# A change to a kernel

A Trainium2 kernel in raw Bass. Each change is traced through the code before it is run; then its result is given, and at the end why.

## The inputs

From the reference program:

~~~python
kernel_name = 'mk_metaformer_d1_conv_nhwc1024_r4_d81d26'
~~~

The reference program's inputs, by name, type and shape:

~~~text
x: float32 [1, 64, 32, 256]
L0_conv_pairs: float32 [1, 32, 32, 32]
L0_conv_ln_m_g: float32 [64]
L0_conv_ln_m_b: float32 [64]
L0_conv_ln_p_g: float32 [32]
L0_conv_ln_p_b: float32 [32]
L0_conv_Wq: float32 [64, 64]
L0_conv_Wk: float32 [64, 64]
L0_conv_Wv: float32 [64, 64]
L0_conv_Wg: float32 [64, 64]
L0_conv_bg: float32 [64]
L0_conv_Wb: float32 [32, 8]
L0_conv_Wo: float32 [64, 64]
L0_conv_bo: float32 [64]
L0_ffn_router_w: float32 [256, 8]
L0_ffn_router_b: float32 [8]
L0_ffn_gate_w: float32 [8, 256, 512]
L0_ffn_gate_b: float32 [8, 512]
L0_ffn_up_w: float32 [8, 256, 512]
L0_ffn_up_b: float32 [8, 512]
L0_ffn_down_w: float32 [8, 512, 256]
L0_ffn_down_b: float32 [8, 256]
~~~

## The kernel

This version passes the check below. Parts that the changes do not touch are left out, as marked.

~~~python
import concourse.bass as bass
from concourse import mybir
from contextlib import ExitStack
D_MODEL = 64
N_SEQ = 32
L_COL = 256
HEADS = 8
D_HEAD = D_MODEL // HEADS
P_DIM = 32
EXPERTS = 8
FF = 512
P = 128
N_HALF = N_SEQ // 2
QUADS = N_HALF // 4
L_HALF = L_COL // 2
GROUP = 4
CHUNK = 16
PAIR = 2 * CHUNK
PAIRS = L_COL // PAIR
TOK = CHUNK * N_SEQ
VCOL = D_HEAD + 1
Q_SCALE = float(D_HEAD) ** -0.5
TOKENS = D_MODEL * N_SEQ
TILES = TOKENS // P
TOP_K = 2
SLOTS = P
BLOCKS = (TOKENS * TOP_K + EXPERTS * (SLOTS - 1)) // SLOTS
BODY = (BLOCKS - 3) // 4
W_EXP = 2 * 2 * FF + (FF // P) * L_COL
W_PIECE = W_EXP // 3
ASSIGN = TILES * TOP_K
PIECES = 4
PIECE = ASSIGN // PIECES
EPS_COL = 1e-6
EPS_TOK = 1e-5
def build(nc, x, pairs, ln_m_g, ln_m_b, ln_p_g, ln_p_b, Wq, Wk, Wv, Wg, bg, Wb, Wo, bo,
          router_w, router_b, gate_w, gate_b, up_w, up_b, down_w, down_b, out):
    fp32, fp16, i32 = mybir.dt.float32, mybir.dt.float16, mybir.dt.int32
    ALU, ACT, AX = mybir.AluOpType, mybir.ActivationFunctionType, mybir.AxisListType
    ctx = ExitStack()
    with ctx:
        def sb(name, shape, dt=fp32):
            return ctx.enter_context(nc.sbuf_tensor(name, shape, dt))
        def sem(name):
            return ctx.enter_context(nc.semaphore(name))
# ... lines 46 to 66 left out
        bias_t = sb("bias_t", [64, 2 * P], fp16)
        pick = sb("pick", [64, P], fp16)
        head_mask = sb("head_mask", [P, GROUP])
        kb_head = sb("kb_head", [P, GROUP])
# ... lines 71 to 78 left out
        before = k_lo[:, 384:512]
        banks = ctx.enter_context(nc.psum_tensor("bank", [P, 8, 512], fp32))
        bank = [banks[:, i, :] for i in range(8)]
# ... lines 82 to 117 left out
        g_col, b_col, bo_col, bg_col, qb_col, kb_col, vb_col, gb_col = (small[:, 144 + i:145 + i] for i in range(8))
        v_tile = [v_t[:, i, :].rearrange("p (t h b c) -> p t h b c", t=8, h=HEADS, b=GROUP) for i in range(2)]
        N_TABLES = 11
        N_CONST, N_PAR, N_CENTER, N_ONES, N_PREP = 10, 18, 7, 2 + 2 * 4, 1 + 1 + 1 + 1 + 2
# ... lines 122 to 124 left out
        rw_sb = small[:, 192:208].rearrange("p (c e) -> p c e", c=2)
# ... lines 126 to 136 left out
        ws_flat = w_stage[:].rearrange("p k w -> p (k w)")
        def two(flat, at, size, dt=None, parts=None):
            out2 = []
            for i in range(2):
                t = flat[:, at + size * i:at + size * (i + 1)]
                t = t.bitcast(dt) if dt else t
                out2.append(t.rearrange("p (c t) -> p c t", c=parts) if parts else t)
            return out2
# ... lines 145 to 192 left out
        def steps(eng, signal):
            count = [0]
            def step(ins):
                ins.then_inc(signal, 1)
                count[0] += 1
                eng.wait_ge(signal, count[0])
                return count[0]
            return step
        names = """
            const_p const_v z_in0 z_in1 dve_step x_in0 x_in1 x_in2 x_in3 par_in pairs_in pair_par_in r_in
            w_in0 w_in1 w_in2 w_prep ones_ready pair_v pool_pair root_out table_loaded
            stats_ready mean_ready negm_ready xcol_dve xcol_act cen_ready sq_ready sum_ready pair_stats
            ztok_ready zhi_ready zlo_pool zlo_dve ztr_ready zst_act zst_dve
            pe_prep pe_bias vec_copied bias_copied
            q_ps k_ps v_ps g_ps s_ps av_ps at_ps wo_ps
            q_ready k_ready max_ready sub_ready exp_ready et_ready v_ready
            rden_ready norm_ready gate_ready gate_one gated_ready x1_ready w_hi_done w_hi_pool w_lo_done
            rw_ready rt_ps rt_sb logit_ps lt_ready lt_ps rs_ready xn_act xn_pool rows_out x1_out
            route_p sel_ready route_ps shift_ready prob_ready den_ready wfirst_ready w_ready
            block_ready values_pool place_ready tab_ps tables_ready bias_rows up_rows zero_ready pad_out
# ... lines 213 to 215 left out
        token_rows = nc.dram_tensor("token_rows", (TOKENS, L_COL), fp32, kind="Internal").ap()
# ... lines 217 to 219 left out
        def _(sp):
# ... lines 221 to 224 left out
            for h in range(2):
# ... lines 226 to 230 left out
                sp.dma_start(wo_half[rows, :], Wo).then_inc(s["par_in"], 16)
            sp.dma_start(rw_sb, router_w.rearrange("(c p) e -> p c e", p=P)).then_inc(s["r_in"], 16)
            sp.dma_start(rb_row, router_b.partition_broadcast(P)).then_inc(s["r_in"], 16)
            def load_weights(e):
                parts = (gate_w[e].rearrange("(c p) i -> p c i", p=P), up_w[e].rearrange("(c p) i -> p c i", p=P),
                         down_w[e].rearrange("(c p) l -> p c l", p=P))
                for k in range(3):
                    if e >= 1:
                        if k < 2:
                            sp.wait_ge(s["w_hi_done"], 2 * (e - 1) + k + 1)
                        sp.wait_ge(s["w_lo_done"], 3 * (e - 1) + k + 1)
                    c = 2 if k < 2 else 4
                    sp.dma_start(w_stage[:, k, :].rearrange("p (c i) -> p c i", c=c),
                                 parts[k]).then_inc(s[f"w_in{k}"], 16)
            def copy_tokens(j):
                if j == 4:
                    sp.wait_ge(s["zst_dve"], 1 + QUADS)
                if j >= 4:
                    sp.wait_ge(s["g_ps"], j - 1)
                sp.dma_start(z_pair[j % 2], z_flat[:, PAIR * N_SEQ * j:PAIR * N_SEQ * (j + 1)])\
                    .then_inc(s[f"z_in{j % 2}"], 16)
            load_weights(0)
            sp.wait_ge(s["zst_act"], QUADS - 1)
            sp.wait_ge(s["zst_dve"], 1)
            copy_tokens(2)
            copy_tokens(3)
# ... lines 257 to 296 left out
        def _(pool):
            const = steps(pool, s["const_p"])
            def eye(t):
                const(pool.memset(t, 0.0))
                const(pool.affine_select(out=t, in_=t, compare_op=ALU.not_equal, fill=1.0, base=0,
                                         pattern=[[-1, t.shape[1]]], channel_multiplier=1))
# ... lines 303 to 321 left out
            for t in v_tile:
                for u in range(4):
                    ones(pool.memset(t[32 * u:32 * u + 32, :, :, u, D_HEAD], 1.0))
            pool.wait_ge(s["pair_v"], 1)
            pair(pool.tensor_tensor(pr[0], pr[0], rstd_b, ALU.mult))
            def prepare_weights():
                pool.wait_ge(s["par_in"], 16 * N_PAR)
                prep(pool.tensor_scalar(w_fold, w_raw, g_col, None, ALU.mult))
            def split_weights():
                prep(pool.tensor_tensor(w_lo[0:64, :], w_fold[0:64, :], w_hi[0:64, :], ALU.subtract))
                for b in range(2):
                    rows = slice(64 * b, 64 * b + 64)
                    prep(pool.tensor_scalar(wo_half2[rows, b, :], wo_half[rows, :], 0.5, None, ALU.mult))
# ... lines 335 to 341 left out
            def gate_plus_one(j):
                pool.wait_ge(s["gate_ready"], j + 1)
                pool.tensor_scalar(gate[:, j % 2, :], gate[:, j % 2, :], 1.0, None, ALU.add).then_inc(s["gate_one"], 1)
            def weights_low(e, pieces):
                for k in pieces:
                    pool.wait_ge(s["w_hi_done"], 2 * e + k + 1)
                    hi = w_exp[:, bass.ds(e * 2 * W_EXP + k * W_PIECE, W_PIECE)]
                    lo = w_exp[:, bass.ds(e * 2 * W_EXP + W_EXP + k * W_PIECE, W_PIECE)]
                    pool.tensor_tensor(lo, w_stage[:, k, :], hi, ALU.subtract).then_inc(s["w_lo_done"], 1)
            def weights_split(e):
                k = 2
                pool.wait_ge(s[f"w_in{k}"], 16 * (e + 1))
                pool.tensor_copy(w_exp[:, bass.ds(e * 2 * W_EXP + k * W_PIECE, W_PIECE)], w_stage[:, k, :])\
                    .then_inc(s["w_hi_pool"], 1)
                pool.wait_ge(s["w_hi_pool"], e + 1)
                hi = w_exp[:, bass.ds(e * 2 * W_EXP + k * W_PIECE, W_PIECE)]
                lo = w_exp[:, bass.ds(e * 2 * W_EXP + W_EXP + k * W_PIECE, W_PIECE)]
                pool.tensor_tensor(lo, w_stage[:, k, :], hi, ALU.subtract).then_inc(s["w_lo_done"], 1)
            def pool_step(j):
                if j == 0:
                    gate_plus_one(0)
                weights_low(j, [0])
                if j + 1 < PAIRS:
                    gate_plus_one(j + 1)
                weights_low(j, [1])
                weights_split(j)
# ... lines 368 to 371 left out
            def table(ins):
                ins.then_inc(s["route_p"], 1)
                n_r[0] += 1
                pool.wait_ge(s["route_p"], n_r[0])
# ... lines 376 to 394 left out
            pool.wait_ge(s["prob_ready"], 1)
            pool.tensor_scalar(r_den, r_exp, 1.0, None, ALU.add).then_inc(s["den_ready"], 1)
            weight = steps(pool, s["w_ready"])
            pool.wait_ge(s["wfirst_ready"], 1)
# ... lines 399 to 402 left out
            for piece in range(PIECES):
                if piece == PIECES // 2:
                    pool.tensor_tensor(r_values[:, TILES:, 0:BLOCKS], r_block[:, TILES:, :],
                                       tid_f.unsqueeze(2).broadcast_to([P, TILES, BLOCKS]), ALU.mult)                        .then_inc(s["values_pool"], 1)
                cols = slice(PIECE * piece, PIECE * (piece + 1))
                for part, w in ((1, r_wh), (2, r_wl)):
# ... lines 409 to 415 left out
            def gather(b):
                if b >= 2:
                    pool.wait_ge(s["xt_ps"], b - 1)
                pool.indirect_dma_start(xg[b % 2], None, token_rows,
                                        bass.IndirectOffsetOnAxis(t_gather[:, b:b + 1], 0))\
                    .then_inc(s[f"x_got{b % 2}"], 16)
            def scatter(b):
                landed = [pool.value_load(t_landed[i][0:1, b:b + 1], min_val=16, max_val=8 * BLOCKS + 8)
                          for i in range(2)] if b >= 2 else []
                pool.wait_ge(s["y_ready"], b + 1)
                if b == 1:
                    pool.wait_ge(s["y_landed0"], 16)
                for i in range(len(landed)):
                    pool.wait_ge(s[f"y_landed{i}"], landed[i])
                pool.indirect_dma_start(out, bass.IndirectOffsetOnAxis(t_scatter[:, b:b + 1], 0), yw[b % 2], None,
                                        compute_op=ALU.add).then_inc(s[f"y_landed{b % 2}"], 16)
            for b in range(3):
                gather(b)
# ... lines 434 to 440 left out
        def _(pe):
            def keep_warm(count, free_bank=bank[7]):
                for _ in range(count):
                    pe.matmul(free_bank[:], ident_h[:], ones_h[:].unsqueeze(1).broadcast_to([P, 4, P]),
                              start=True, stop=True)
            def fold_vectors():
                pe.wait_ge(s["par_in"], 16 * N_PAR)
                for h in range(2):
                    for k in range(4):
                        pe.matmul(bank[7][64 * h:64 * h + 64, k:k + 1], w_raw[0:64, 64 * k:64 * k + 64],
                                  b_col[0:64, :], start=True, stop=True)
                pe.wait_ge(s["r_in"], 32)
                for c in range(2):
                    mm = pe.matmul(bank[7][:, 8:16], minus_mean, rw_sb[:, c, :], start=(c == 0), stop=(c == 1))
                mm.then_inc(s["pe_prep"], 1)
            def pair_bias():
                pe.wait_ge(s["pair_v"], 2)
                pe.wait_ge(s["pair_par_in"], 12 * 16)
                for i in range(N_SEQ):
                    rows = slice(32 * (i // 8), 32 * (i // 8) + 32)
                    out_v = bank[6][rows, 0:64].rearrange("p (h i) -> p h i", i=8)
                    mm = pe.matmul(out_v[:, :, i % 8], pr[1][rows, i % 8, :], wb_sb[rows, :], start=True, stop=True)
                mm.then_inc(s["pe_bias"], 1)
            def centre(k):
                h, q = stages[k]
                if k < QUADS:
                    pe.wait_ge(s["xcol_act"] if q == 1 else s["xcol_dve"], {0: 4, 2: 8, 1: 4, 3: 10}[q])
                    if q == 3:
                        pe.wait_ge(s["xcol_act"], 6)
                if k == QUADS + 2:
                    pe.wait_ge(s["bias_copied"], 8)
                if k == QUADS + 3:
                    pe.wait_ge(s["vec_copied"], 1)
                for i in range(4):
                    mm = pe.matmul(bank[k][:, P * i:P * i + P], x_col[q][i][:, L_HALF * h:L_HALF * h + L_HALF],
                                   center, start=True, stop=True)
                mm.then_inc(s["cen_ready"], 1)
            def stack_tokens(k):
                pe.wait_ge(s["zlo_dve"] if k % 2 else s["zlo_pool"], k // 2 + 1)
                if k >= QUADS:
                    pe.wait_ge(s["ztok_ready"], 2 * QUADS)
                if k >= QUADS + 2:
                    pe.wait_ge(s["zst_dve"], k - QUADS)
                dst = stacked[k].bitcast(fp16)
                for t in range(8):
                    mm = pe.transpose(dst[:, P * t:P * t + P], z_parts[k][:, t, :, :].rearrange("p s d -> p (s d)"),
                                      ident_h[:])
                mm.then_inc(s["ztr_ready"], 1)
            pe.wait_ge(s["const_p"], N_CONST)
            pe.wait_ge(s["const_v"], N_CENTER)
            pair_bias()
            fold_vectors()
            for k in range(2 * QUADS):
                centre(k)
            for k in range(QUADS):
                stack_tokens(k)
            def tokens_of(j, par):
                return z_flat[:, PAIR * N_SEQ * j:PAIR * N_SEQ * (j + 1)] if isinstance(j, int) else z_pair[par]
            def project(j, z, first=False):
                if first:
                    pe.wait_ge(s["w_prep"], N_PREP)
                    pe.wait_ge(s["zst_act"], QUADS - 1)
                    pe.wait_ge(s["zst_dve"], 1)
                else:
                    pe.wait_ge(s["v_ready"], GROUP * j)
                    pe.wait_ge(s["gate_ready"], j)
                for k, ready in ((0, "q_ps"), (1, "k_ps")):
                    for w, st in ((w_hi, True), (w_lo, False)):
                        for c in range(2):
                            mm = pe.matmul(bank[k if first else 4 + k][64 * c:64 * c + 64, :],
                                           w[:, 64 * k:64 * k + 64],
                                           z[:, TOK * c:TOK * c + TOK], start=st, stop=not st)
                    mm.then_inc(s[ready], 1)
            def values(j, z):
                pe.wait_ge(s["q_ready"], j + 1)
                for t in range(8):
                    for w, st in ((w_hi, True), (w_lo, False)):
                        mm = pe.matmul(bank[4][:, D_MODEL * t:D_MODEL * t + D_MODEL],
                                       z[:, P * t:P * t + P], w[:, 128:192], start=st, stop=not st)
                mm.then_inc(s["v_ps"], 1)
            def gates(j, z):
                pe.wait_ge(s["k_ready"], GROUP * (j + 1))
                for w, st in ((w_hi, True), (w_lo, False)):
                    for c in range(2):
                        mm = pe.matmul(bank[5][64 * c:64 * c + 64, :], w[:, 192:256],
                                       z[:, TOK * c:TOK * c + TOK]
                                       .rearrange("p (q u n) -> p u q n", q=4, u=4), start=st, stop=not st)
                mm.then_inc(s["g_ps"], 1)
            def scores(j, par, first=False):
                pe.wait_ge(s["k_ready"], GROUP * (j + 1))
                if not first:
                    pe.wait_ge(s["sub_ready"], 2 * j)
                for c in range(2):
                    for g in range(2):
                        pe.matmul(bank[2 * c + g], pick[:],
                                  bias_t[:, P * g:P * g + P].unsqueeze(1).broadcast_to([64, 4, P]),
                                  start=True, stop=False, skip_group_check=True)
                for q in range(4):
                    for u in range(4):
                        i = 4 * q + u
                        for c in range(2):
                            for g in range(2):
                                r0 = 64 * c + 32 * g
                                mm = pe.matmul(bank[2 * c + g][32 * u:32 * u + 32, P * q:P * q + P],
                                               q_sb[par][r0:r0 + 32, 32 * i:32 * i + 32],
                                               k_exp[r0:r0 + 32, :, 32 * i:32 * i + 32],
                                               start=False, stop=True, skip_group_check=True)
                mm.then_inc(s["s_ps"], 1)
            def attend(j, c, par, first=False):
                pe.wait_ge(s["et_ready"], 2 * j + c + 1)
                if c == 0:
                    pe.wait_ge(s["v_ready"], GROUP * (j + 1))
                if not (first and c == 0):
                    pe.wait_ge(s["norm_ready"], 2 * j + c)
                av = bank[6][:, 0:4 * HEADS * VCOL].rearrange("p (u h v) -> p u h v", u=4, h=HEADS)
                for h in range(HEADS):
                    for q in range(4):
                        mm = pe.matmul(av[32 * q:32 * q + 32, :, h, :],
                                       e_t[:, c, h // 4, P * q + 32 * (h % 4):P * q + 32 * (h % 4) + 32],
                                       v_tile[par][:, 4 * c + q, h, :, :], start=True, stop=True)
                mm.then_inc(s["av_ps"], 1)
            def turn_result(j):
                pe.wait_ge(s["norm_ready"], 2 * (j + 1))
                pe.wait_ge(s["x1_ready"], 1 + j)
                for u in range(4):
                    mm = pe.transpose(bank[7][:, P * u:P * u + P], att_n[:, u, :, :].rearrange("p c v -> p (c v)"),
                                      ident[:])
                mm.then_inc(s["at_ps"], 1)
            def project_out(j):
                pe.wait_ge(s["gated_ready"], j + 1)
                turned = att_t[:].rearrange("p (u q h n) -> p h q u n", u=4, q=4, h=2)
                for c in range(2):
                    for h in range(2):
                        mm = pe.matmul(bank[7][64 * h:64 * h + 64, 256 * c:256 * c + 256], wo_half2[:, c, :],
                                       turned[:, h], start=True, stop=True)
                mm.then_inc(s["wo_ps"], 1)
            def pe_step(j, par, first=False):
                z = tokens_of(j + 1, 1 - par)
                if not isinstance(j, int):
                    pe.wait_ge(s[f"z_in{1 - par}"], 8 * (j + 1) if par else 8 * j)
                project(j + 1, z)
                if not first:
                    turn_result(j - 1)
                values(j + 1, z)
                if not first:
                    project_out(j - 1)
                attend(j, 0, par, first=first)
                scores(j + 1, 1 - par)
                gates(j + 1, z)
                attend(j, 1, par)
            z = tokens_of(0, 0)
            project(0, z, first=True)
            pe.wait_ge(s["ztok_ready"], 2 * QUADS)
            values(0, z)
            for k in range(QUADS, 2 * QUADS):
                stack_tokens(k)
            scores(0, 0, first=True)
            gates(0, z)
            pe_step(0, 0, first=True)
            with pe.Fori(0, PAIRS // 2 - 1) as i:
                pe_step(2 * i + 1, 1)
                pe_step(2 * i + 2, 0)
            def router_tokens(c, k):
                if c == 1:
                    pe.wait_ge(s["rt_sb"], k + 1)
                for t in range(4):
                    mm = pe.transpose(bank[k][:, P * t:P * t + P], x_rows[:, 4 * k + t, P * c:P * c + P], ident[:])
                mm.then_inc(s["rt_ps"], 1)
            def router_logits(c, k):
                pe.wait_ge(s["rt_sb"], 4 * c + k + 1)
                mm = pe.matmul(bank[4][32 * k:32 * k + 32, :], rw_pad[:, c, :], x_t[c][k], start=(c == 0),
                               stop=(c == 1), skip_group_check=True)
                if c == 1 and k == 3:
                    mm.then_inc(s["logit_ps"], 1)
# ... lines 615 to 661 left out
            GU = [[bank[0], bank[1]], [bank[2], bank[3]]]
            XT, HT, YB = bank[4], bank[5], bank[6]
            expert_reg = [pe.alloc_register(f"pe_expert{i}") for i in range(2)]
            def load_expert(b, par):
                pe.reg_load(expert_reg[par], t_expert[0:1, bass.ds(b, 1)])
            def weights_of(par):
                return pe.snap(expert_reg[par], min_val=0, max_val=EXPERTS - 1) * (2 * W_EXP)
            def tokens_in(turn, par, first=False):
                b = 2 * turn + par
                pe.wait_ge(s[f"x_got{par}"], 16 * (turn + 1))
                if not first:
                    pe.wait_ge(s["xl_ready"], b)
                for c in range(2):
                    mm = pe.transpose(XT[:, P * c:P * c + P], xg[par][:, P * c:P * c + P], ident[:])
                mm.then_inc(s["xt_ps"], 1)
            def hidden(b, par, k, e, first=False):
                if k == 0:
                    pe.wait_ge(s["xl_ready"], b + 1)
                if not first:
                    pe.wait_ge(s["gadd_ready"] if k == 0 else s["uadd_ready"], b - 1)
                n = 0
                for xs, w in ((x_hi, 0), (x_hi, 1), (x_lo, 0)):
# ... lines 684 to 689 left out
            def hidden_turned(b, par, first=False):
                pe.wait_ge(s["h_ready"], b + 1)
                if not first:
                    pe.wait_ge(s["hl_ready"], b)
                for c in range(4):
                    mm = pe.transpose(HT[:, P * c:P * c + P], h_sb[par][:, P * c:P * c + P], ident[:])
                mm.then_inc(s["ht_ps"], 1)
# ... lines 697 to 741 left out
        def _(act):
# ... lines 743 to 745 left out
            for i in range(4):
                rows = slice(32 * i, 32 * i + 32)
                act.dma_start(pair_g[rows, :], ln_p_g.rearrange("(c a) -> c a", a=1)).then_inc(s["pair_par_in"], 16)
                act.dma_start(pair_b[rows, :], ln_p_b.rearrange("(c a) -> c a", a=1)).then_inc(s["pair_par_in"], 16)
                act.dma_start(wb_sb[rows, :], Wb).then_inc(s["pair_par_in"], 16)
            act.wait_ge(s["pair_stats"], 16)
            act.wait_ge(s["const_v"], N_CENTER)
# ... lines 753 to 756 left out
            for n in (4, 5, 6, 7, 14, 15):
                act.activation(x_col[n // 4][n % 4], x_rows[:, n, :], ACT.Identity, bias=neg_mean[:, n:n + 1],
                               scale=rs_col[:, n:n + 1]).then_inc(s["xcol_act"], 1)
            def squared(k):
                act.wait_ge(s["cen_ready"], k + 1)
                if k >= QUADS:
                    act.wait_ge(s["sum_ready"], k - QUADS + 1)
                act.activation(squares[k % QUADS], bank[k], ACT.Square, scale=1.0 / 8).then_inc(s["sq_ready"], 1)
            def token_roots(h):
                act.wait_ge(s["sum_ready"], QUADS * (h + 1))
                act.activation(sd_all[h], sum_tok[h], ACT.Sqrt, bias=eps_tok).then_inc(s["root_out"], 1)
            def high_parts(k):
                act.wait_ge(s["ztok_ready"], k + 1)
                act.activation(z_parts[k][:, :, 0, :], z_tok[k].rearrange("p (t d) -> p t d", t=8),
                               ACT.Copy).then_inc(s["zhi_ready"], 1)
            def stack_out(k):
                h, q = stages[k]
                act.wait_ge(s["ztr_ready"], k + 1)
                act.activation(z_stack_v[:, h, :, :, 4 * q:4 * q + 4],
                               stacked[k].bitcast(fp16).rearrange("p (i h l) -> p l h i", i=4, h=2),
                               ACT.Copy).then_inc(s["zst_act"], 1)
            for k in range(QUADS):
                squared(k)
            token_roots(0)
            for k in range(QUADS, 2 * QUADS):
                squared(k)
            for k in range(QUADS):
                high_parts(k)
            for k in range(QUADS - 1):
                stack_out(k)
            def values_out(j):
                act.wait_ge(s["v_ps"], j + 1)
                if j == 0:
                    act.wait_ge(s["ones_ready"], N_ONES)
                if j >= 2:
                    act.wait_ge(s["av_ps"], 2 * (j - 1))
                for u in range(GROUP):
                    rows = slice(32 * u, 32 * u + 32)
                    act.activation(v_tile[j % 2][rows, :, :, u, 0:D_HEAD],
                                   bank[4][rows, :].rearrange("p (t h c) -> p t h c", t=8, h=HEADS),
                                   ACT.Copy).then_inc(s["v_ready"], 1)
            def gate_tanh(j):
                act.wait_ge(s["g_ps"], j + 1)
                if j >= 2:
                    act.wait_ge(s["gated_ready"], j - 1)
                act.activation(gate[:, j % 2, :], bank[5], ACT.Tanh, bias=gb_col, scale=0.5)\
                    .then_inc(s["gate_ready"], 1)
            def queries_out(j):
                act.wait_ge(s["q_ps"], j + 1)
                if j >= 2:
                    act.wait_ge(s["s_ps"], j - 1)
                act.activation(q_sb[j % 2], bank[4 if j else 0], ACT.Identity, bias=qb_col, scale=Q_SCALE)\
                    .then_inc(s["q_ready"], 1)
            def keys_out(j):
                act.wait_ge(s["k_ps"], j + 1)
                if j >= 1:
                    act.wait_ge(s["s_ps"], j)
                for h in range(GROUP):
                    act.activation(k_exp[:, h, :], bank[5 if j else 1], ACT.Identity, bias=kb_head[:, h:h + 1],
                                   scale=head_mask[:, h:h + 1]).then_inc(s["k_ready"], 1)
            def exps(j, c):
                act.wait_ge(s["sub_ready"], 2 * j + c + 1)
                act.activation(s_exp[:, c, :, :], s_exp[:, c, :, :], ACT.Exp).then_inc(s["exp_ready"], 1)
            def weights_high(e, k):
                act.wait_ge(s[f"w_in{k}"], 16 * (e + 1))
                act.activation(w_exp[:, bass.ds(e * 2 * W_EXP + k * W_PIECE, W_PIECE)], w_stage[:, k, :],
                               ACT.Copy).then_inc(s["w_hi_done"], 1)
            def act_step(j):
                more = j + 1 < PAIRS
                if more:
                    queries_out(j + 1)
                exps(j, 0)
                if more:
                    keys_out(j + 1)
                exps(j, 1)
                weights_high(j, 0)
                if more:
                    values_out(j + 1)
                    gate_tanh(j + 1)
                weights_high(j, 1)
            token_roots(1)
            queries_out(0)
            keys_out(0)
            for k in range(QUADS, 2 * QUADS):
                high_parts(k)
            values_out(0)
            gate_tanh(0)
            for j in range(PAIRS):
                act_step(j)
            def tokens_out(c, k):
                act.wait_ge(s["rt_ps"], 4 * c + k + 1)
                act.activation(x_t[c][k], bank[k][:], ACT.Copy).then_inc(s["rt_sb"], 1)
            tokens_out(0, 0)
            tokens_out(0, 1)
            tokens_out(0, 2)
            tokens_out(0, 3)
            def normalised(n):
                act.activation(xn[:, n, :], x_rows[:, n, :], ACT.Identity, bias=neg_mean[:, n:n + 1],
                               scale=rs_col[:, n:n + 1]).then_inc(s["xn_act"], 1)
# ... lines 856 to 862 left out
            act.wait_ge(s["logit_ps"], 1)
            act.activation(logit_t, bank[4][:], ACT.Copy).then_inc(s["lt_ready"], 1)
            act.wait_ge(s["rs_ready"], 1)
            for n in range(TILES - 4):
# ... lines 867 to 870 left out
            def tokens_high(b, par, first=False):
                act.wait_ge(s["xt_ps"], b + 1)
                if not first:
                    act.wait_ge(s["gu_ps"], 2 * (b - 1))
                act.activation(x_hi[par], bank[4][:, 0:L_COL].rearrange("p (c t) -> p c t", c=2),
                               ACT.Copy).then_inc(s["xh_ready"], 1)
            def silu(b, par, first=False):
                act.wait_ge(s["gadd_ready"], b + 1)
                if not first:
                    act.wait_ge(s["h_ready"], b - 1)
                act.activation(g_silu[par], g_sum[par], ACT.Silu).then_inc(s["silu_ready"], 1)
            def hidden_high(b, par, first=False):
                act.wait_ge(s["ht_ps"], b + 1)
                act.activation(h_hi[par], bank[5][:].rearrange("p (c t) -> p c t", c=4),
                               ACT.Copy).then_inc(s["hh_ready"], 1)
            def weigh(b, par, first=False):
                act.wait_ge(s["yadd_ready"], b + 1)
                if b >= 2:
                    act.wait_ge(s[f"y_landed{b % 2}"], 16 * (b // 2))
                act.activation(yw[par], y_sum[par], ACT.Copy, scale=t_weight[:, bass.ds(b, 1)])\
                    .then_inc(s["y_ready"], 1)
            def act_block(b, par, first=False, more=2):
                hidden_high(b, par, first=first)
                if more >= 1:
                    silu(b + 1, 1 - par, first=first)
                if more >= 2:
                    tokens_high(b + 2, par)
                weigh(b, par, first=first)
# ... lines 899 to 907 left out
        def _(dve):
            step = steps(dve, s["dve_step"])
            n_v = [0]
            def const(ins):
                ins.then_inc(s["const_v"], 1)
                n_v[0] += 1
            def rsqrt(k, y, v, eps, sd, t, ready):
                dve.wait_ge(s["root_out"], k + 1)
                step(dve.reciprocal(y, sd))
                step(dve.scalar_tensor_tensor(out=t, in0=v, scalar=eps, in1=y, op0=ALU.add, op1=ALU.mult))
                step(dve.scalar_tensor_tensor(out=t, in0=t, scalar=-0.5, in1=y, op0=ALU.mult, op1=ALU.mult))
                last = dve.scalar_tensor_tensor(out=y, in0=t, scalar=1.5, in1=y, op0=ALU.add, op1=ALU.mult)
                if ready:
                    last.then_inc(ready, 1)
                else:
                    step(last)
# ... lines 924 to 945 left out
            def statistics(rows, done):
                for n in rows:
                    dve.bn_stats(bn[:, n, :], x_rows[:, n, :]).then_inc(s["stats_ready"], 1)
                dve.wait_ge(s["stats_ready"], done + len(rows))
                for n in rows:
                    dve.bn_aggr(mv[:, n, :], bn[:, n, :]).then_inc(s["mean_ready"], 1)
# ... lines 952 to 957 left out
            step(dve.transpose(pr[1].rearrange("p i c -> p (i c)"), pr[0].rearrange("p i c -> p (i c)")))
            dve.wait_ge(s["pair_par_in"], 12 * 16)
            dve.tensor_scalar(pr[1], pr[1], pair_g, pair_b, ALU.mult, ALU.add).then_inc(s["pair_v"], 1)
            rsqrt(1, rs_col, mv[:, :, 1], EPS_COL, sd_col, tmp_col, None)
            dve.scalar_tensor_tensor(out=neg_mean, in0=mv[:, :, 0], scalar=-1.0, in1=rs_col, op0=ALU.mult,
                                     op1=ALU.mult).then_inc(s["negm_ready"], 1)
            def columns(q, count=4):
                for i in range(count):
                    n = 4 * q + i
                    dve.tensor_scalar(x_col[q][i], x_rows[:, n, :], mv[:, n, 0:1], rs_col[:, n:n + 1],
                                      ALU.subtract, ALU.mult).then_inc(s["xcol_dve"], 1)
            columns(0)
            columns(2)
            columns(3, 2)
            dve.wait_ge(s["pe_bias"], 1)
            bias_v = [bias_t[32 * i:32 * i + 32, :].rearrange("p (h i) -> p h i", i=N_SEQ) for i in range(2)]
            for i in range(4):
                rows, cols = slice(32 * i, 32 * i + 32), slice(8 * i, 8 * i + 8)
                dve.tensor_copy(bias_v[0][:, :, cols], bank[6][rows, 0:64].rearrange("p (h i) -> p h i", i=8))\
                    .then_inc(s["bias_copied"], 1)
            dve.wait_ge(s["bias_copied"], 4)
            for i in range(4):
                rows, cols = slice(32 * i, 32 * i + 32), slice(8 * i, 8 * i + 8)
                dve.tensor_tensor(bias_v[1][:, :, cols], bank[6][rows, 0:64].rearrange("p (h i) -> p h i", i=8),
                                  bias_v[0][:, :, cols], ALU.subtract).then_inc(s["bias_copied"], 1)
            dve.wait_ge(s["pe_prep"], 1)
            step(dve.tensor_scalar(qb_col, bank[7][:, 0:1], Q_SCALE, None, ALU.mult))
            step(dve.tensor_copy(kb_col, bank[7][:, 1:2]))
            step(dve.tensor_scalar(kb_head[:], head_mask[:], kb_col, None, ALU.mult))
            step(dve.tensor_copy(vb_col, bank[7][:, 2:3]))
            step(dve.tensor_scalar(gb_col, bank[7][:, 3:4], bg_col, 0.5, ALU.add, ALU.mult))
            dve.tensor_tensor(rw_sb, rw_sb, bank[7][:, 8:16].unsqueeze(1).broadcast_to([P, 2, EXPERTS]),
                              ALU.add).then_inc(s["vec_copied"], 1)
            def token_sums(h):
                for k in range(QUADS * h, QUADS * (h + 1)):
                    dve.wait_ge(s["sq_ready"], k + 1)
                    dve.tensor_reduce(sum_tok[h][:, 8 * (k % QUADS):8 * (k % QUADS) + 8],
                                      squares[k % QUADS].rearrange("p (t d) -> p t d", t=8),
                                      AX.X, ALU.add).then_inc(s["sum_ready"], 1)
            def token_norms(h):
                dve.wait_ge(s["sum_ready"], QUADS * (h + 1))
                rsqrt(2 + h, rs_tok[h], sum_tok[h], EPS_TOK, sd_all[h], tmp_tok[h], None)
                for k in range(QUADS * h, QUADS * (h + 1)):
                    r = rs_tok[h][:, 8 * (k % QUADS):8 * (k % QUADS) + 8].unsqueeze(2).broadcast_to([P, 8, D_MODEL])
                    dve.tensor_tensor(z_tok[k].rearrange("p (t d) -> p t d", t=8),
                                      bank[k].rearrange("p (t d) -> p t d", t=8), r,
                                      ALU.mult).then_inc(s["ztok_ready"], 1)
            def low_part(k):
                dve.wait_ge(s["zhi_ready"], k + 1)
                dve.tensor_tensor(z_parts[k][:, :, 1, :], z_tok[k].rearrange("p (t d) -> p t d", t=8),
                                  z_parts[k][:, :, 0, :], ALU.subtract).then_inc(s["zlo_dve"], 1)
            def stack_out(k):
                h, q = stages[k]
                dve.wait_ge(s["ztr_ready"], k + 1)
                dve.tensor_copy(z_stack_v[:, h, :, :, 4 * q:4 * q + 4],
                                stacked[k].bitcast(fp16).rearrange("p (i h l) -> p l h i", i=4, h=2))\
                    .then_inc(s["zst_dve"], 1)
            token_sums(0)
            token_norms(0)
            low_part(1)
            low_part(3)
            token_sums(1)
            stack_out(3)
            token_norms(1)
            low_part(5)
            low_part(7)
            def row_maxes(j, c):
                dve.wait_ge(s["s_ps"], j + 1)
                dve.tensor_reduce(maxes[:, c, :], banks[:, 2 * c:2 * c + 2, :].rearrange("p g (a m) -> p (g a) m", m=N_SEQ),
                                  AX.X, ALU.max).then_inc(s["max_ready"], 1)
            def soften(j, c):
                dve.wait_ge(s["max_ready"], 2 * j + c + 1)
                if j >= 1:
                    dve.wait_ge(s["et_ready"], 2 * (j - 1) + c + 1)
                rows = "p g (a m) -> p (g a) m"
                dve.tensor_tensor(s_exp[:, c, :, :].rearrange(rows, m=N_SEQ),
                                  banks[:, 2 * c:2 * c + 2, :].rearrange(rows, m=N_SEQ),
                                  maxes[:, c, :].unsqueeze(2).broadcast_to([P, 2 * CHUNK, N_SEQ]),
                                  ALU.subtract).then_inc(s["sub_ready"], 1)
            def turn(j, c):
                dve.wait_ge(s["exp_ready"], 2 * j + c + 1)
                if j >= 1:
                    dve.wait_ge(s["av_ps"], 2 * (j - 1) + c + 1)
                dve.transpose(e_t[:, c, :, :].rearrange("p g t -> p (g t)"),
                              s_exp[:, c, :, :].rearrange("p g t -> p (g t)")).then_inc(s["et_ready"], 1)
            def normalise(j, c):
                dve.wait_ge(s["av_ps"], 2 * j + c + 1)
                av = bank[6][:, 0:4 * HEADS * VCOL].rearrange("p (u h v) -> p u h v", u=4, h=HEADS)
                rd = rden[:, c, :].rearrange("p (u h) -> p u h", u=4)
                dve.reciprocal(rd, av[:, :, :, D_HEAD]).then_inc(s["rden_ready"], 1)
                dve.wait_ge(s["rden_ready"], 2 * j + c + 1)
                if j >= 1:
                    dve.wait_ge(s["at_ps"], j)
                dve.tensor_tensor(att_n[:, :, c, :].rearrange("p u (h d) -> p u h d", h=HEADS), av[:, :, :, 0:D_HEAD],
                                  rd.unsqueeze(3).broadcast_to([P, 4, HEADS, D_HEAD]),
                                  ALU.mult).then_inc(s["norm_ready"], 1)
            def apply_gate(j):
                dve.wait_ge(s["at_ps"], j + 1)
                dve.wait_ge(s["gate_one"], j + 1)
                if j >= 1:
                    dve.wait_ge(s["wo_ps"], j)
                dve.scalar_tensor_tensor(out=att_t[:], in0=bank[7], scalar=vb_col, in1=gate[:, j % 2, :],
                                         op0=ALU.add, op1=ALU.mult).then_inc(s["gated_ready"], 1)
            def add_rows(j):
                dve.wait_ge(s["wo_ps"], j + 1)
                dst = x_rows[:, :, PAIR * j:PAIR * (j + 1)]
                dve.scalar_tensor_tensor(out=dst, in0=bank[7].rearrange("p (l n) -> p n l", l=PAIR),
                                         scalar=bo_col, in1=dst, op0=ALU.add, op1=ALU.add).then_inc(s["x1_ready"], 1)
            def dve_step(j):
                if j >= 1:
                    normalise(j - 1, 0)
                row_maxes(j, 0)
                soften(j, 0)
                if j >= 1:
                    normalise(j - 1, 1)
                row_maxes(j, 1)
                if j >= 1:
                    apply_gate(j - 1)
                turn(j, 0)
                soften(j, 1)
                if j >= 1:
                    add_rows(j - 1)
                turn(j, 1)
            for k in range(QUADS, 2 * QUADS):
                stack_out(k)
            dve.sem_inc(s["x1_ready"], 1)
            for j in range(PAIRS):
                dve_step(j)
            normalise(PAIRS - 1, 0)
            normalise(PAIRS - 1, 1)
            dve.memset(rw_pad, 0.0).then_inc(s["rw_ready"], 1)
            dve.wait_ge(s["rw_ready"], 1)
            dve.tensor_copy(rw_pad[:, :, 0:EXPERTS], rw_sb).then_inc(s["rw_ready"], 1)
            head, tail = slice(0, L_COL - 2 * PAIR), slice(L_COL - 2 * PAIR, L_COL)
            dve.wait_ge(s["x1_ready"], 1 + PAIRS - 2)
            for n in range(TILES // 2):
# ... lines 1094 to 1133 left out
            step(dve.tensor_tensor(r_sel.rearrange("p (e n) -> p n e", e=EXPERTS), r_top[:, 0], r_top[:, 1], ALU.add))
            dve.tensor_tensor_scan(r_incl, r_keep, r_sel, 0.0, ALU.mult, ALU.add).then_inc(s["sel_ready"], 1)
            dve.tensor_tensor(r_exp, r_m2, r_m1, ALU.subtract).then_inc(s["shift_ready"], 1)
            dve.wait_ge(s["route_ps"], 1)
# ... lines 1138 to 1194 left out
            def tokens_low(b, par, first=False):
                dve.wait_ge(s["xh_ready"], b + 1)
                dve.tensor_tensor(x_lo[par], bank[4][:, 0:L_COL].rearrange("p (c t) -> p c t", c=2), x_hi[par],
                                  ALU.subtract).then_inc(s["xl_ready"], 1)
            def expert_of(b):
                return dve.value_load(t_expert[0:1, bass.ds(b, 1)], min_val=0, max_val=EXPERTS - 1)
            def gate_bias(b, par, e, first=False):
                dve.wait_ge(s["gu_ps"], 2 * b + 1)
                if not first:
                    dve.wait_ge(s["silu_ready"], b - 1)
                dve.tensor_tensor(g_sum[par], bank[2 * par][:], gate_b_all[:, bass.ds(e * FF, FF)], ALU.add)\
                    .then_inc(s["gadd_ready"], 1)
            def up_bias(b, par, e, first=False):
                dve.wait_ge(s["gu_ps"], 2 * b + 2)
                dve.tensor_tensor(u_sum[par], bank[2 * par + 1][:], up_b_all[:, bass.ds(e * FF, FF)], ALU.add)\
                    .then_inc(s["uadd_ready"], 1)
            def gated(b, par, first=False):
                dve.wait_ge(s["silu_ready"], b + 1)
                dve.wait_ge(s["uadd_ready"], b + 1)
                if not first:
                    dve.wait_ge(s["ht_ps"], b - 1)
                dve.tensor_tensor(h_sb[par], g_silu[par], u_sum[par], ALU.mult).then_inc(s["h_ready"], 1)
            def hidden_low(b, par):
                dve.wait_ge(s["hh_ready"], b + 1)
                dve.tensor_tensor(h_lo[par], bank[5][:].rearrange("p (c t) -> p c t", c=4), h_hi[par],
                                  ALU.subtract).then_inc(s["hl_ready"], 1)
            def down_bias(b, par, e, first=False):
                dve.wait_ge(s["y_ps"], b + 1)
                dve.tensor_tensor(y_sum[par], bank[6][:, 0:L_COL], down_b_all[:, bass.ds(e * L_COL, L_COL)], ALU.add)\
                    .then_inc(s["yadd_ready"], 1)
            def dve_block(b, par, first=False, more=2):
                if more >= 1:
                    e1 = expert_of(b + 1)
                    gate_bias(b + 1, 1 - par, e1, first=first)
                hidden_low(b, par)
                if more >= 1:
                    up_bias(b + 1, 1 - par, e1)
                if more >= 2:
                    tokens_low(b + 2, par)
                if more >= 1:
                    gated(b + 1, 1 - par, first=first)
                down_bias(b, par, expert_of(b), first=first)
# ... lines 1237 to 1250 left out
_INS = ['x', 'L0_conv_pairs', 'L0_conv_ln_m_g', 'L0_conv_ln_m_b', 'L0_conv_ln_p_g', 'L0_conv_ln_p_b', 'L0_conv_Wq',
# ... lines 1252 to 1254 left out
def kernel(**inputs):
# ... lines 1256 to 1261 left out
    for name in _INS:
        a = _np.ascontiguousarray(inputs[name])
        arrays[f"in_{name}_dram"] = a
        args.append(nc.dram_tensor(f"in_{name}_dram", a.shape, _mybir.dt.from_np(a.dtype), kind="ExternalInput").ap())
    args.append(nc.dram_tensor("out_dram", (TOKENS + SLOTS, L_COL), _mybir.dt.float32, kind="ExternalOutput").ap())
# ... lines 1267 to 1270 left out
~~~

## The check

Each version is built for the chip and then run in the instruction-level simulator with its race detector on. The run must end, and the outputs must be finite and agree with the reference within bounds. A version can fail by a data race, a semaphore race, a deadlock, NaN or inf, wrong values, a read of memory that it has not written, or a refusal by the build. The simulator fills memory that was never written with NaN and refuses most reads of bytes that still belong to an earlier tile.

## Change 1, to the kernel above

~~~diff
--- before.py
+++ after.py
@@ -203,7 +203,7 @@
             w_in0 w_in1 w_in2 w_prep ones_ready pair_v pool_pair root_out table_loaded
             stats_ready mean_ready negm_ready xcol_dve xcol_act cen_ready sq_ready sum_ready pair_stats
             ztok_ready zhi_ready zlo_pool zlo_dve ztr_ready zst_act zst_dve
-            pe_prep pe_bias vec_copied bias_copied
+            pe_prep pe_bias vec_copied bias_high bias_copied
             q_ps k_ps v_ps g_ps s_ps av_ps at_ps wo_ps
             q_ready k_ready max_ready sub_ready exp_ready et_ready v_ready
             rden_ready norm_ready gate_ready gate_one gated_ready x1_ready w_hi_done w_hi_pool w_lo_done
@@ -244,7 +244,8 @@
                                  parts[k]).then_inc(s[f"w_in{k}"], 16)
             def copy_tokens(j):
                 if j == 4:
-                    sp.wait_ge(s["zst_dve"], 1 + QUADS)
+                    sp.wait_ge(s["zst_dve"], 3)
+                    sp.wait_ge(s["zst_act"], QUADS + 1)
                 if j >= 4:
                     sp.wait_ge(s["g_ps"], j - 1)
                 sp.dma_start(z_pair[j % 2], z_flat[:, PAIR * N_SEQ * j:PAIR * N_SEQ * (j + 1)])\
@@ -455,7 +456,6 @@
                 mm.then_inc(s["pe_prep"], 1)
             def pair_bias():
                 pe.wait_ge(s["pair_v"], 2)
-                pe.wait_ge(s["pair_par_in"], 12 * 16)
                 for i in range(N_SEQ):
                     rows = slice(32 * (i // 8), 32 * (i // 8) + 32)
                     out_v = bank[6][rows, 0:64].rearrange("p (h i) -> p h i", i=8)
@@ -468,7 +468,7 @@
                     if q == 3:
                         pe.wait_ge(s["xcol_act"], 6)
                 if k == QUADS + 2:
-                    pe.wait_ge(s["bias_copied"], 8)
+                    pe.wait_ge(s["bias_copied"], 4)
                 if k == QUADS + 3:
                     pe.wait_ge(s["vec_copied"], 1)
                 for i in range(4):
@@ -479,8 +479,10 @@
                 pe.wait_ge(s["zlo_dve"] if k % 2 else s["zlo_pool"], k // 2 + 1)
                 if k >= QUADS:
                     pe.wait_ge(s["ztok_ready"], 2 * QUADS)
-                if k >= QUADS + 2:
-                    pe.wait_ge(s["zst_dve"], k - QUADS)
+                if k == QUADS + 2:
+                    pe.wait_ge(s["zst_dve"], 2)
+                if k == QUADS + 3:
+                    pe.wait_ge(s["zst_act"], QUADS)
                 dst = stacked[k].bitcast(fp16)
                 for t in range(8):
                     mm = pe.transpose(dst[:, P * t:P * t + P], z_parts[k][:, t, :, :].rearrange("p s d -> p (s d)"),
@@ -488,12 +490,17 @@
                 mm.then_inc(s["ztr_ready"], 1)
             pe.wait_ge(s["const_p"], N_CONST)
             pe.wait_ge(s["const_v"], N_CENTER)
+            pe.wait_ge(s["pair_v"], 1)
+            keep_warm(12)
             pair_bias()
+            for k in range(QUADS):
+                centre(k)
             fold_vectors()
-            for k in range(2 * QUADS):
+            for k in range(QUADS, 2 * QUADS - 1):
                 centre(k)
             for k in range(QUADS):
                 stack_tokens(k)
+            centre(2 * QUADS - 1)
             def tokens_of(j, par):
                 return z_flat[:, PAIR * N_SEQ * j:PAIR * N_SEQ * (j + 1)] if isinstance(j, int) else z_pair[par]
             def project(j, z, first=False):
@@ -528,7 +535,9 @@
                 mm.then_inc(s["g_ps"], 1)
             def scores(j, par, first=False):
                 pe.wait_ge(s["k_ready"], GROUP * (j + 1))
-                if not first:
+                if first:
+                    pe.wait_ge(s["bias_copied"], 4)
+                else:
                     pe.wait_ge(s["sub_ready"], 2 * j)
                 for c in range(2):
                     for g in range(2):
@@ -590,12 +599,14 @@
                 attend(j, 1, par)
             z = tokens_of(0, 0)
             project(0, z, first=True)
+            keep_warm(12, bank[3])
+            scores(0, 0, first=True)
             pe.wait_ge(s["ztok_ready"], 2 * QUADS)
             values(0, z)
+            gates(0, z)
             for k in range(QUADS, 2 * QUADS):
                 stack_tokens(k)
-            scores(0, 0, first=True)
-            gates(0, z)
+            pe.wait_ge(s["zst_act"], QUADS + 1)
             pe_step(0, 0, first=True)
             with pe.Fori(0, PAIRS // 2 - 1) as i:
                 pe_step(2 * i + 1, 1)
@@ -775,10 +786,18 @@
                 act.activation(z_stack_v[:, h, :, :, 4 * q:4 * q + 4],
                                stacked[k].bitcast(fp16).rearrange("p (i h l) -> p l h i", i=4, h=2),
                                ACT.Copy).then_inc(s["zst_act"], 1)
+            def bias_high():
+                act.wait_ge(s["pe_bias"], 1)
+                bias_v = bias_t[0:32, :].rearrange("p (h i) -> p h i", i=N_SEQ)
+                for i in range(4):
+                    rows, cols = slice(32 * i, 32 * i + 32), slice(8 * i, 8 * i + 8)
+                    act.activation(bias_v[:, :, cols], bank[6][rows, 0:64].rearrange("p (h i) -> p h i", i=8),
+                                   ACT.Copy).then_inc(s["bias_high"], 1)
+            bias_high()
             for k in range(QUADS):
                 squared(k)
             token_roots(0)
-            for k in range(QUADS, 2 * QUADS):
+            for k in range(QUADS, 2 * QUADS - 1):
                 squared(k)
             for k in range(QUADS):
                 high_parts(k)
@@ -803,6 +822,8 @@
                     .then_inc(s["gate_ready"], 1)
             def queries_out(j):
                 act.wait_ge(s["q_ps"], j + 1)
+                if j == 0:
+                    act.wait_ge(s["vec_copied"], 1)
                 if j >= 2:
                     act.wait_ge(s["s_ps"], j - 1)
                 act.activation(q_sb[j % 2], bank[4 if j else 0], ACT.Identity, bias=qb_col, scale=Q_SCALE)\
@@ -834,13 +855,16 @@
                     values_out(j + 1)
                     gate_tanh(j + 1)
                 weights_high(j, 1)
-            token_roots(1)
+            squared(2 * QUADS - 1)
             queries_out(0)
             keys_out(0)
+            token_roots(1)
             for k in range(QUADS, 2 * QUADS):
                 high_parts(k)
             values_out(0)
             gate_tanh(0)
+            stack_out(QUADS + 1)
+            stack_out(QUADS + 3)
             for j in range(PAIRS):
                 act_step(j)
             def tokens_out(c, k):
@@ -969,25 +993,12 @@
             columns(0)
             columns(2)
             columns(3, 2)
-            dve.wait_ge(s["pe_bias"], 1)
             bias_v = [bias_t[32 * i:32 * i + 32, :].rearrange("p (h i) -> p h i", i=N_SEQ) for i in range(2)]
-            for i in range(4):
-                rows, cols = slice(32 * i, 32 * i + 32), slice(8 * i, 8 * i + 8)
-                dve.tensor_copy(bias_v[0][:, :, cols], bank[6][rows, 0:64].rearrange("p (h i) -> p h i", i=8))\
-                    .then_inc(s["bias_copied"], 1)
-            dve.wait_ge(s["bias_copied"], 4)
+            dve.wait_ge(s["bias_high"], 4)
             for i in range(4):
                 rows, cols = slice(32 * i, 32 * i + 32), slice(8 * i, 8 * i + 8)
                 dve.tensor_tensor(bias_v[1][:, :, cols], bank[6][rows, 0:64].rearrange("p (h i) -> p h i", i=8),
                                   bias_v[0][:, :, cols], ALU.subtract).then_inc(s["bias_copied"], 1)
-            dve.wait_ge(s["pe_prep"], 1)
-            step(dve.tensor_scalar(qb_col, bank[7][:, 0:1], Q_SCALE, None, ALU.mult))
-            step(dve.tensor_copy(kb_col, bank[7][:, 1:2]))
-            step(dve.tensor_scalar(kb_head[:], head_mask[:], kb_col, None, ALU.mult))
-            step(dve.tensor_copy(vb_col, bank[7][:, 2:3]))
-            step(dve.tensor_scalar(gb_col, bank[7][:, 3:4], bg_col, 0.5, ALU.add, ALU.mult))
-            dve.tensor_tensor(rw_sb, rw_sb, bank[7][:, 8:16].unsqueeze(1).broadcast_to([P, 2, EXPERTS]),
-                              ALU.add).then_inc(s["vec_copied"], 1)
             def token_sums(h):
                 for k in range(QUADS * h, QUADS * (h + 1)):
                     dve.wait_ge(s["sq_ready"], k + 1)
@@ -1012,12 +1023,22 @@
                 dve.tensor_copy(z_stack_v[:, h, :, :, 4 * q:4 * q + 4],
                                 stacked[k].bitcast(fp16).rearrange("p (i h l) -> p l h i", i=4, h=2))\
                     .then_inc(s["zst_dve"], 1)
+            def copy_vectors():
+                dve.wait_ge(s["pe_prep"], 1)
+                step(dve.tensor_scalar(qb_col, bank[7][:, 0:1], Q_SCALE, None, ALU.mult))
+                step(dve.tensor_copy(kb_col, bank[7][:, 1:2]))
+                step(dve.tensor_scalar(kb_head[:], head_mask[:], kb_col, None, ALU.mult))
+                step(dve.tensor_copy(vb_col, bank[7][:, 2:3]))
+                step(dve.tensor_scalar(gb_col, bank[7][:, 3:4], bg_col, 0.5, ALU.add, ALU.mult))
+                dve.tensor_tensor(rw_sb, rw_sb, bank[7][:, 8:16].unsqueeze(1).broadcast_to([P, 2, EXPERTS]),
+                                  ALU.add).then_inc(s["vec_copied"], 1)
             token_sums(0)
             token_norms(0)
             low_part(1)
             low_part(3)
+            copy_vectors()
+            stack_out(3)
             token_sums(1)
-            stack_out(3)
             token_norms(1)
             low_part(5)
             low_part(7)
@@ -1078,8 +1099,8 @@
                 if j >= 1:
                     add_rows(j - 1)
                 turn(j, 1)
-            for k in range(QUADS, 2 * QUADS):
-                stack_out(k)
+            stack_out(QUADS)
+            stack_out(QUADS + 2)
             dve.sem_inc(s["x1_ready"], 1)
             for j in range(PAIRS):
                 dve_step(j)
~~~

### Trace

1. Hunks in diff order, with QUADS=4, PAIRS=8, GROUP=4.
- Names: a `bias_high` semaphore.
- `copy_tokens(4)`: `zst_dve`>=5 becomes `zst_dve`>=3 with `zst_act`>=5.
- `pair_bias`: drops the `pair_par_in` wait (wb_sb, bank 6).
- `centre(6)`: `bias_copied` 8 becomes 4.
- `stack_tokens`: k=6 waits `zst_dve` 2, k=7 waits `zst_act` 4.
- PE prologue: `pair_v`>=1, 12 warm matmuls on bank 7; centre 0-3, fold (bank 7), centre 4-6, stack 0-3, centre 7.
- `scores` first: `bias_copied` 4.
- PE after project(0): warm on bank 3, scores, values, gates, stack 4-7, `zst_act`>=5.
- ACT: `bias_high()` reads bank 6 and writes bias_t[0:32]; squared(7) moved after stack_out(2); `vec_copied` wait in queries_out(0); token_roots(1) after keys_out(0); stack_out(5) and (7) added.
- DVE: high bias copies removed; `copy_vectors` after low_part(3); stack_out(3) before token_sums(1); only stack_out(4) and (6) at the end.

2. Does dropping `pair_par_in` leave wb_sb unordered? ACT issues 3 DMAs x 4 trips, 192 in all. DVE runs `dve.wait_ge(s["pair_par_in"], 12 * 16)` before the operation that raises `pair_v` to 2, and PE waits `pair_v`>=2. The DMA skill page says the full count means the data landed; 192 is the full sum, so the order passes through DVE.

3. Warm matmuls on bank 7. They follow `const_p` and `const_v`. The writer of ones_h is in left-out lines; nothing printed contradicts its being one of the counted constants. The output is 4 x 128 = 512 fp32, one bank. Fold then overwrites its columns with start=True on the same queue, and PE matmuls complete in order, as the TensorE page of the Trainium skill states. No reader touches bank 7 before `pe_prep`.

4. The bias split. PE raises `pe_bias` on its last matmul. ACT makes four copies of [32,8,8] from bank 6 partitions 32i to bias_t partitions 0-31, fp16 in SBUF, the same shapes the old DVE copy used. `bias_high` reaches 4. DVE waits 4, reads bank 6 and bias_v[0], writes bias_v[1], and raises `bias_copied` to 4. ACT and DVE therefore never read bank 6 together. Centre(6) waits 4, so both readers are finished; scores(0) waits 4 as well.

5. Can `bias_high()` block ACT into a cycle? It needs pair_bias, hence `pair_v` 2, hence early root work that precedes it on ACT. The six `xcol_act` activations also precede it. DVE's wait for `bias_high` comes after columns(3,2), so no centre input is stuck behind it. No cycle.

6. The vector columns. Fold follows centre(3) and needs only `par_in` and `r_in`, both SP loads. DVE reaches copy_vectors after low_part(3), reads bank 7, and raises `vec_copied` after five stepped operations. Centre(7) waits `vec_copied`, so it does not overwrite bank 7 early. Readers of qb_col and kb_head on ACT wait `vec_copied`; gb_col and vb_col readers come later through the same chain.

7. First-half run by hand. Centre 0-3 gives `cen_ready` 4; squared 0-3; sums give `sum_ready` 4; token_roots(0) makes `root_out` 3, which rsqrt(2) wants. Centre 4-6 proceed; squared(6) waits `cen_ready` 7 and `sum_ready` 3. High parts 0-3 follow, then DVE lows 1 and 3, with Pool's evens in left-out lines. PE stacks 0-3, `ztr_ready` 4. ACT does stack_out 0-2. DVE does copy_vectors, then stack_out(3), `zst_dve` 1. Nothing here needs centre(7), squared(7) or token_sums(1).

8. Second half. Centre(7) makes `cen_ready` 8; squared(7) has `sum_ready` 4 already. Project(0) waits `zst_act` 3, `zst_dve` 1 and `w_prep`; old queries_out(0) also preceded high_parts(4), so `w_prep` cannot depend on those. queries_out(0) and keys_out(0) then release scores. DVE token_sums(1) reaches 8, token_roots(1) raises `root_out` to 4, token_norms(1) gives `ztok_ready` 8, and PE does values and gates. High parts 4-7 come from ACT before values_out(0); Pool and DVE make the lows.

9. The `zst` counts. DVE: stack 3, 4, 6 give 1, 2, 3. ACT: stack 0, 1, 2, 5, 7 give 1 to 5. PE k=6 waits `zst_dve` 2 = stack_out(4), which waits `ztr_ready` 5 and follows low_part(7) on DVE. PE k=7 waits `zst_act` 4 = stack_out(5), which follows values_out(0) and gate_tanh(0), both fed by earlier PE work. The last `zst_act` is 5 and `zst_dve` 3, exactly what `copy_tokens(4)` waits for. Each semaphore has one incrementing engine.

10. Which banks hold stacked[4..7], given scores and gates now run before them? The definition is left out. The old first scores and gates wrote banks 0-3 and 5 directly after stacking, waiting only `k_ready`, with no wait on DVE's stack_out; old values(0) had just put bank 4 in use. That leaves 6 and 7, in agreement with the k and k+2 reuse waits and with the `x1_ready` seed before turn_result writes bank 7. New bank 7 reads by ACT are closed by `pe.wait_ge(s["zst_act"], QUADS + 1)`; bank 6 by attend's `et_ready`, raised by DVE after stack_out(6).

11. Warm on bank 3: stacked[0..3] cannot sit in 4-7, which still hold centred tokens. Project's waits `zst_act` 3 and `zst_dve` 1 cover every reader of 0-3. Scores later restarts bank 3 on the same queue.

12. Moved orders that could expose shared bytes. High parts 0-3 and stack_out 0-2 now precede centre(7), which reads x_col; queries_out(0) and keys_out(0) now precede the end of token_sums(1), which reads squares. If z_parts or z_stack shared bytes with x_col, or q_sb or k_exp with squares, a race or wrong values would follow. Those allocations are left out and the printed lines show no such sharing. Expert weights into w_exp still come after ACT's stack_out(7), hence after `ztr_ready` 8, so an overlay there remains safe.

13. One added semaphore stays well below 256, the count on the core, of which some are reserved. Operands are fp16 or fp32 on engines that may reach them; only ACT and DVE read PSUM.

14. Weighing: no printed line gives a fault. The riskiest new access is ACT's late read of bank 7 in stack_out(7), closed by PE's `zst_act` wait before pe_step(0). The remaining doubt is hidden aliasing around the late centre(7). The forecast is a pass.

Verdict before the run: it passes the check (chance of passing: 80 in 100).

### Result

The version passed the check.

## Why change 1 passed

A near version deadlocked:

~~~text
DeadlockException: Deadlock detected!
simulate(): machine quiescent with 54 timeline(s) still parked — deadlock:
  core 0 I-1605: parked on SemWait { wait: SyncWait { sync_type: semaphore, id: 142, ant_name: Some("bias_copied"), wait_mode: sem_ge_imm, wait_value: Some(8), wait_reg: None }, receive_overhead_ns: 29 }
  core 0 I-258: parked on SemWait { wait: SyncWait { sync_type: semaphore, id: 160, ant_name: Some("gate_ready"), wait_mode: sem_ge_imm, wait_value: Some(1), wait_reg: None }, receive_overhead_ns: 35 }
[cut]
~~~

From that version to this one:

~~~diff
--- before.py
+++ after.py
@@ -537,5 +537,5 @@
                 pe.wait_ge(s["k_ready"], GROUP * (j + 1))
                 if first:
-                    pe.wait_ge(s["bias_copied"], 8)
+                    pe.wait_ge(s["bias_copied"], 4)
                 else:
                     pe.wait_ge(s["sub_ready"], 2 * j)
~~~

The wait most easily broken is the one on `bias_copied`. Change 1 removes the four DVE copies that raised it and moves them to ACT under `bias_high`. Only the four DVE `tensor_tensor` instructions still raise `bias_copied`, so its final value is 4, not 8. The first `scores` call can therefore wait for at most 4. At 4, both halves of `bias_t` are complete, because DVE waits `bias_high` at 4 before its first subtraction.

The near version differs only by `pe.wait_ge(s["bias_copied"], 8)` there. The message names that semaphore and value for I-1605, so this is PE's first `scores` wait. With PE parked, `gates(0, z)` is not issued and `g_ps` stays at 0. `gate_tanh(0)` on ACT then cannot raise `gate_ready`. I-258, parked on `gate_ready` at 1, is likely Pool's `gate_plus_one(0)`.

The rule comes from the code and the message: a wait cannot ask for more than all the increments that can reach it. In the kernel before the change, 8 was right, because four copies and four subtractions raised the same semaphore. A chip run of the near version was not run; the printed counts would leave the same wait unmet there.

The trace in hindsight. The forecast was right. Step 4 decided it: `bias_copied` reaches 4, and both `centre(6)` and the first `scores` wait for 4. Step 9 made the same kind of count for `zst_act`, 5, and `zst_dve`, 3, and both recount correctly.

No conclusion of a step is shown false, but two reasons are loose. Step 11 says that banks 4-7 still hold centred tokens when `stacked[0..3]` are written; that fits the old order, but in the new one `centre(7)` comes after these stacks, so bank 7 then holds the columns from `fold_vectors`. Step 12 says that `stack_out` 0-2 precede `centre(7)` and that `queries_out(0)` and `keys_out(0)` precede the end of `token_sums(1)`; the printed waits only allow those orders and do not force them. Step 10 inferred which banks hold `stacked[4..7]`, and which of the two ACT reads, because the definition is left out. Step 12 left the aliasing of `squares`, `x_col` and `z_parts` open. Step 13's "well below 256" rests on a name list partly left out. The pass shows that the simulator met no race there and that the build accepted the semaphores; it does not print the layout.

To carry over. When some increments of a semaphore move to a new semaphore, recount the total the old one can still reach and compare it with every wait on it, including one newly added in a first-trip branch.
